# Expert-weight splitting rescheduled across ScalarE and VectorE, with the first expert tile started before the output projection ends

A Trainium2 kernel in raw Bass, reviewed for correctness before it was run.

## The reference

~~~python
import numpy as np
import jax
import jax.numpy as jnp
def _softmax(x, axis=-1):
    return jax.nn.softmax(x, axis=axis)
def _gelu(x):
    return jax.nn.gelu(x, approximate=True)
def _silu(x):
    return jax.nn.silu(x)
def _sigmoid(x):
    return jax.nn.sigmoid(x)
def _layernorm(x, axis=-1, eps=1e-05):
    m = jnp.mean(x, axis=axis, keepdims=True)
    v = jnp.var(x, axis=axis, keepdims=True)
    return (x - m) / jnp.sqrt(v + eps)
def _scatter_add(tgt, idx, src, axis=0):
    return tgt.at[idx].add(src)
def _segment_sum(src, seg, n):
    return jax.ops.segment_sum(src, seg, n)
kernel_name = 'mk_recurrent_d1_jaxref_r4_035958'
def setup_inputs(seed: int=0):
    np.random.seed(seed)
    _w = jnp.asarray
    def _L0_attn_setup():
        import jax, jax.numpy as jnp
        import numpy as np
        D_MODEL = 256
        N_HEADS = 16
        D_HEAD = D_MODEL // N_HEADS
        EPS = 1e-05
        @jax.custom_vjp
        def spike(x):
            return (x >= 0).astype(x.dtype)
        def _spike_fwd(x):
            return (spike(x), x)
        def _spike_bwd(x, g):
            return (g / (1.0 + (jnp.pi * x) ** 2),)
        spike.defvjp(_spike_fwd, _spike_bwd)
        def lif(x, v_th):
            return spike(x - v_th)
        def layer_norm(x, g, b):
            mu = jnp.mean(x, axis=-1, keepdims=True)
            var = jnp.mean((x - mu) ** 2, axis=-1, keepdims=True)
            return (x - mu) * jax.lax.rsqrt(var + EPS) * g + b
        def log_pe_bias(n_q, n_k):
            pos_q = jnp.arange(n_q)[:, None]
            pos_k = jnp.arange(n_k)[None, :]
            dist = jnp.abs(pos_q - pos_k).astype(jnp.float32)
            max_len = max(n_q, n_k)
            bias = jnp.ceil(jnp.log2((max_len - 1) / (dist + 1.0)))
            return jnp.maximum(bias, 0.0)
        key = jax.random.key(seed)
        ks = jax.random.split(key, 16)
        D = D_MODEL
        std = 1.0 / np.sqrt(D)
        inp = {'query': jax.random.normal(ks[0], (2, 512, D), dtype=jnp.float32), 'Wq': jax.random.normal(ks[1], (D, D), dtype=jnp.float32) * std, 'bq': jnp.zeros((D,), jnp.float32), 'Wk': jax.random.normal(ks[2], (D, D), dtype=jnp.float32) * std, 'bk': jnp.zeros((D,), jnp.float32), 'Wv': jax.random.normal(ks[3], (D, D), dtype=jnp.float32) * std, 'bv': jnp.zeros((D,), jnp.float32), 'Wo': jax.random.normal(ks[4], (D, D), dtype=jnp.float32) * std, 'bo': jnp.zeros((D,), jnp.float32), 'gq': jnp.ones((D,), jnp.float32), 'betaq': jnp.zeros((D,), jnp.float32), 'gk': jnp.ones((D,), jnp.float32), 'betak': jnp.zeros((D,), jnp.float32), 'gv': jnp.ones((D,), jnp.float32), 'betav': jnp.zeros((D,), jnp.float32), 'go': jnp.ones((D,), jnp.float32), 'betao': jnp.zeros((D,), jnp.float32), 'scale': jnp.asarray(np.sqrt(1.0 / D_HEAD), jnp.float32)}
        return inp
    _L0_attn_in = _L0_attn_setup()
    def _L0_ffn_setup():
        import jax, jax.numpy as jnp
        import numpy as np
        EPS = 1e-06
        N_EXPERTS = 8
        def _rms_norm(x, scale, eps=EPS):
            mean_sq = jnp.mean(x.astype(jnp.float32) ** 2, axis=-1, keepdims=True)
            s = scale.astype(jnp.float32) * jax.lax.rsqrt(mean_sq + eps)
            return x * s.astype(x.dtype)
        def _dist2(x, y):
            nx = jnp.sum(x ** 2, axis=-1)[..., :, None]
            ny = jnp.sum(y ** 2, axis=-1)[..., None, :]
            return nx + ny - 2.0 * (x @ y.T)
        key = jax.random.key(seed)
        ks = jax.random.split(key, 5)
        dim, hidden, E = (256, 512, N_EXPERTS)
        x = jax.random.normal(ks[0], (4, 512, dim), dtype=jnp.float32)
        scale = jnp.ones((dim,), dtype=jnp.float32)
        centroids = jax.random.normal(ks[1], (E, dim), dtype=jnp.float32)
        up_w = jax.random.normal(ks[2], (E, dim, hidden * 2), dtype=jnp.float32) * dim ** (-0.5)
        down_w = jax.random.normal(ks[3], (E, hidden, dim), dtype=jnp.float32) * hidden ** (-0.5)
        return {'x': x, 'scale': scale, 'centroids': centroids, 'up_w': up_w, 'down_w': down_w}
    _L0_ffn_in = _L0_ffn_setup()
    _d = {'L0_attn_query': _L0_attn_in['query'], 'L0_attn_Wq': _L0_attn_in['Wq'], 'L0_attn_bq': _L0_attn_in['bq'], 'L0_attn_Wk': _L0_attn_in['Wk'], 'L0_attn_bk': _L0_attn_in['bk'], 'L0_attn_Wv': _L0_attn_in['Wv'], 'L0_attn_bv': _L0_attn_in['bv'], 'L0_attn_Wo': _L0_attn_in['Wo'], 'L0_attn_bo': _L0_attn_in['bo'], 'L0_attn_gq': _L0_attn_in['gq'], 'L0_attn_betaq': _L0_attn_in['betaq'], 'L0_attn_gk': _L0_attn_in['gk'], 'L0_attn_betak': _L0_attn_in['betak'], 'L0_attn_gv': _L0_attn_in['gv'], 'L0_attn_betav': _L0_attn_in['betav'], 'L0_attn_go': _L0_attn_in['go'], 'L0_attn_betao': _L0_attn_in['betao'], 'L0_attn_scale': _L0_attn_in['scale'], 'L0_ffn_scale': _L0_ffn_in['scale'], 'L0_ffn_centroids': _L0_ffn_in['centroids'], 'L0_ffn_up_w': _L0_ffn_in['up_w'], 'L0_ffn_down_w': _L0_ffn_in['down_w']}
    _x0 = _d['L0_attn_query']
    _d['L0_attn_query'] = jax.random.normal(jax.random.fold_in(jax.random.key(seed), 1), (1, 4096, 256), dtype=_x0.dtype)
    del _x0
    return _d
def reference(L0_attn_query, L0_attn_Wq, L0_attn_bq, L0_attn_Wk, L0_attn_bk, L0_attn_Wv, L0_attn_bv, L0_attn_Wo, L0_attn_bo, L0_attn_gq, L0_attn_betaq, L0_attn_gk, L0_attn_betak, L0_attn_gv, L0_attn_betav, L0_attn_go, L0_attn_betao, L0_attn_scale, L0_ffn_scale, L0_ffn_centroids, L0_ffn_up_w, L0_ffn_down_w):
    def _L0_attn_ref(query, Wq, bq, Wk, bk, Wv, bv, Wo, bo, gq, betaq, gk, betak, gv, betav, go, betao, scale):
        import jax, jax.numpy as jnp
        import numpy as np
        D_MODEL = 256
        N_HEADS = 16
        D_HEAD = D_MODEL // N_HEADS
        EPS = 1e-05
        @jax.custom_vjp
        def spike(x):
            return (x >= 0).astype(x.dtype)
        def _spike_fwd(x):
            return (spike(x), x)
        def _spike_bwd(x, g):
            return (g / (1.0 + (jnp.pi * x) ** 2),)
        spike.defvjp(_spike_fwd, _spike_bwd)
        def lif(x, v_th):
            return spike(x - v_th)
        def layer_norm(x, g, b):
            mu = jnp.mean(x, axis=-1, keepdims=True)
            var = jnp.mean((x - mu) ** 2, axis=-1, keepdims=True)
            return (x - mu) * jax.lax.rsqrt(var + EPS) * g + b
        def log_pe_bias(n_q, n_k):
            pos_q = jnp.arange(n_q)[:, None]
            pos_k = jnp.arange(n_k)[None, :]
            dist = jnp.abs(pos_q - pos_k).astype(jnp.float32)
            max_len = max(n_q, n_k)
            bias = jnp.ceil(jnp.log2((max_len - 1) / (dist + 1.0)))
            return jnp.maximum(bias, 0.0)
        B, N, D = query.shape
        H, Dh = (N_HEADS, D_HEAD)
        Q = lif(layer_norm(query @ Wq.T + bq, gq, betaq), 1.0)
        K = lif(layer_norm(query @ Wk.T + bk, gk, betak), 1.0)
        V = lif(layer_norm(query @ Wv.T + bv, gv, betav), 1.0)
        Q = Q.reshape(B, N, H, Dh).transpose(0, 2, 1, 3)
        K = K.reshape(B, N, H, Dh).transpose(0, 2, 1, 3)
        V = V.reshape(B, N, H, Dh).transpose(0, 2, 1, 3)
        qk = jnp.einsum('bhld,bhmd->bhlm', Q, K)
        q_sum = Q.sum(-1, keepdims=True)
        k_sum = K.sum(-1, keepdims=True)
        hamming = q_sum + jnp.swapaxes(k_sum, 2, 3) - 2.0 * qk
        attn = Dh - hamming + log_pe_bias(N, N)[None, None]
        out = jnp.einsum('bhlm,bhmd->bhld', attn * scale, V)
        out = lif(out, 0.5)
        out = out.transpose(0, 2, 1, 3).reshape(B, N, D)
        out = lif(layer_norm(out @ Wo.T + bo, go, betao), 1.0)
        return out
    def _L0_ffn_ref(x, scale, centroids, up_w, down_w):
        import jax, jax.numpy as jnp
        import numpy as np
        EPS = 1e-06
        N_EXPERTS = 8
        def _rms_norm(x, scale, eps=EPS):
            mean_sq = jnp.mean(x.astype(jnp.float32) ** 2, axis=-1, keepdims=True)
            s = scale.astype(jnp.float32) * jax.lax.rsqrt(mean_sq + eps)
            return x * s.astype(x.dtype)
        def _dist2(x, y):
            nx = jnp.sum(x ** 2, axis=-1)[..., :, None]
            ny = jnp.sum(y ** 2, axis=-1)[..., None, :]
            return nx + ny - 2.0 * (x @ y.T)
        skip = x
        xn = _rms_norm(x, scale)
        ids = jnp.argmin(_dist2(xn, centroids), axis=-1)
        out = jnp.zeros_like(x)
        for e in range(N_EXPERTS):
            h = jnp.einsum('bsd,dh->bsh', xn, up_w[e])
            a, g = jnp.split(h, 2, axis=-1)
            y = jnp.einsum('bsh,hd->bsd', a * jax.nn.silu(g), down_w[e])
            out = jnp.where((ids == e)[..., None], y, out)
        return out + skip
    x = L0_attn_query
    xn = _layernorm(x, axis=-1)
    s = _L0_attn_ref(xn, L0_attn_Wq, L0_attn_bq, L0_attn_Wk, L0_attn_bk, L0_attn_Wv, L0_attn_bv, L0_attn_Wo, L0_attn_bo, L0_attn_gq, L0_attn_betaq, L0_attn_gk, L0_attn_betak, L0_attn_gv, L0_attn_betav, L0_attn_go, L0_attn_betao, L0_attn_scale)
    g = _silu(_L0_ffn_ref(xn, L0_ffn_scale, L0_ffn_centroids, L0_ffn_up_w, L0_ffn_down_w))
    x = x + s * g
    return x
_drawn_inputs = setup_inputs
def setup_inputs(seed=0):
    import zlib
    import numpy as np
    out = dict(_drawn_inputs(seed))
    spreads = {'L0_attn_bq': (0.0, 0.1),
     'L0_attn_bk': (0.0, 0.1),
     'L0_attn_bv': (0.0, 0.1),
     'L0_attn_bo': (0.0, 0.1),
     'L0_attn_gq': (1.0, 0.2),
     'L0_attn_betaq': (0.0, 0.1),
     'L0_attn_gk': (1.0, 0.2),
     'L0_attn_betak': (0.0, 0.1),
     'L0_attn_gv': (1.0, 0.2),
     'L0_attn_betav': (0.0, 0.1),
     'L0_attn_go': (1.0, 0.2),
     'L0_attn_betao': (0.0, 0.1),
     'L0_ffn_scale': (1.0, 0.2)}
    factors = {}
    for name, (base, spread) in spreads.items():
        noise = np.random.default_rng([zlib.crc32(name.encode()), seed]).standard_normal(out[name].shape)
        drawn = base * np.exp(spread * noise) if base else spread * noise
        out[name] = jnp.asarray(drawn.astype(out[name].dtype))
    for name, factor in factors.items():
        out[name] = (out[name] * factor).astype(out[name].dtype)
    return out
~~~

## The kernel before

This version passed the check below.

Parts that the change does not touch are left out, as marked.

~~~python
from contextlib import ExitStack
import concourse.bass as bass
from concourse import mybir
ALU = mybir.AluOpType
ACT = mybir.ActivationFunctionType
AX = mybir.AxisListType
F32 = mybir.dt.float32
F32R = mybir.dt.float32r
BF16 = mybir.dt.bfloat16
I32 = mybir.dt.int32
U16 = mybir.dt.uint16
P = 128
N = 4096
D = 256
DC = D // P
NT = N // P
E = 8
HID = 512
HC = HID // P
ST = NT + E - 1
PAD = 16
CH = 4
CT = CH * P
NCH = NT // CH
YW = 3 * D + E
ROWA = 2 * D + 1
LN_EPS = 1e-5
RMS_EPS = 1e-6
G_, B_, BETA_, FS_, SCALE_ = 0, 8, 16, 24, 26
NV = 27
C_NEAR, C_TRI, C_PICK, C_SCAN, C_HEAD, C_SUM, C_END = 0, 384, 640, 896, 1024, 1152, 1280
SPLITS = {4: [(0, 0), (0, 1), (1, 0)], 5: [(1, 1), (5, 0), (6, 0)], 6: [(7, 0), (2, 0)], 7: [(7, 1), (2, 1), (3, 0), (3, 1)],
          8: [(6, 1), (4, 0), (4, 1), (5, 1)]}
SPLIT_ORDER = [unit for c in sorted(SPLITS) for unit in SPLITS[c]]
BY_POOL = [(7, 1)]
def build(nc, x, wq, wk, wv, wo, vectors, centroids, up_w, down_w, consts, blocks, eye, out):
    with ExitStack() as ctx:
        sem = lambda name: ctx.enter_context(nc.semaphore(name))
        block_arena = [(nc.sbuf_base + 63) // 64 * 64]
        def place(name, shape, dt, at=None):
            size = 4 if dt in (F32, F32R, I32) else 2
            for n in shape[1:]:
                size *= n
            size = (size + 31) // 32 * 32
            if at is None:
                at = block_arena[0]
                block_arena[0] += size
            return nc.alloc_sbuf_tensor_at(name, shape, dt, offset=at), at
        up_raw, at_up = place("up_raw", [P, E, DC, 2 * HID], F32)
        up_lo, _ = place("up_lo", [P, E, DC, 2 * HID], F32R, at=at_up)
        down_sb, at_down = place("down_sb", [P, E, HC, D], F32)
        xs, _ = place("xs", [P, NT, D], F32, at=at_up)
# ... lines 53 to 56 left out
        sgn_row, _ = place("sgn_row", [P, 4, D], F32, at=at_down + 26880)
        up_hi, at_hi = place("up_hi", [P, E, DC, 2 * HID], F32R)
        block_arena[0] = at_hi + 8 * DC * HID
        assert (PAD * 2 * D, at_hi % 64) == (8 * DC * HID, 0)
# ... lines 61 to 66 left out
        a_sp = [place(f"a_sp{k}", [P, DC, CT], F32R, at=at_w + 4096 * k)[0] for k in range(2)]
        s_out = [place(f"s_out{k}", [P, CH, D], BF16, at=at_w + 8192 + 2048 * k)[0] for k in range(2)]
        assert at_w2 + 4 * DC * YW - at_w >= 12288
        wo_hi, _ = place("wo_hi", [P, DC, D], F32R)
# ... lines 71 to 153 left out
        bank = [ctx.enter_context(nc.psum_tensor(f"bank{k}", [P, 512], F32)) for k in range(8)]
        rows_a = nc.dram_tensor("rows_a", (N, ROWA), F32, kind="Internal").ap()
        rows_s = nc.dram_tensor("rows_s", (N, D), BF16, kind="Internal").ap()
        slots = nc.dram_tensor("slots", (ST * P, 1), I32, kind="Internal").ap()
# ... lines 158 to 177 left out
        row_put = [sem(f"row_put{k}") for k in range(4)]
        qk_done, v_done, squared, rs_done = sem("qk_done"), sem("v_done"), sem("squared"), sem("rs_done")
        spiked, dots_done, var_n, st_n = sem("spiked"), sem("dots_done"), sem("var_n"), sem("st_n")
        inv_n, nx_done, table_read = sem("inv_n"), sem("nx_done"), sem("table_read")
        sums_done, qt_done, qt_kept = sem("sums_done"), sem("qt_done"), sem("qt_kept")
        hot_done, ranks_done, pos_done, none_put, id_put, ids_back = (
            sem("hot_done"), sem("ranks_done"), sem("pos_done"), sem("none_put"), sem("id_put"), sem("ids_back"))
        m_done, cvec_done, sv_done = sem("m_done"), sem("cvec_done"), sem("sv_done")
        at_done, at_spiked, wo_done, wo_sq, wo_rs, s_made = (sem("at_done"), sem("at_spiked"), sem("wo_done"),
                                                            sem("wo_sq"), sem("wo_rs"), sem("s_made"))
        s_put = [sem(f"s_put{k}") for k in range(2)]
        got_a, got_s = ([sem(f"{name}{k}") for k in range(4)] for name in ("got_a", "got_s"))
        sent = [sem(f"sent{k}") for k in range(4)]
        ext_done, ext_kept, up_done, gate_done, act_done = (sem("ext_done"), sem("ext_kept"), sem("up_done"),
                                                          sem("gate_done"), sem("act_done"))
        raw_scaled = sem("raw_scaled")
        up_high, up_split, pool_split, ext_high = sem("up_high"), sem("up_split"), sem("pool_split"), sem("ext_high")
        hid_high, d_high, d_low = sem("hid_high"), sem("d_high"), sem("d_low")
        eht_done, eht_kept, down_done, z_done, g_done, sg_done, o_done = (
            sem("eht_done"), sem("eht_kept"), sem("down_done"), sem("z_done"), sem("g_done"), sem("sg_done"), sem("o_done"))
        def after(eng, s, count):
            if not isinstance(count, int) or count > 0:
                eng.wait_ge(s, count)
        def tile_of(buffer, t):
            return buffer[:, bass.ds(t, 1), :].rearrange("p a n -> p (a n)")
        def chain(eng, s):
            count = [0]
            def step(ins):
                count[0] += 1
                ins.then_inc(s, 1)
                eng.wait_ge(s, count[0])
            return step
        block = ctx.enter_context(nc.Block())
        @block.sync
        def _(sp):
# ... lines 213 to 238 left out
            for e in range(E):
                sp.dma_start(up_raw[:, e, :, :], up_w[e].rearrange("(c p) n -> p c n", p=P)).then_inc(up_loaded, 16)
            for c in range(NCH):
                if c == 5:
                    sp.wait_ge(id_put, 16 * NT)
                    sp.dma_start(slot_id[:, :], slots.rearrange("(s p) a -> p (s a)", p=P),
                                 allow_slow_non_contiguous=True).then_inc(ids_back, 16)
                sp.wait_ge(s_made, CH * (c + 1))
                sp.dma_start(rows_s[c * CT:(c + 1) * CT, :].rearrange("(t p) n -> p t n", p=P),
                             s_out[c % 2][:, :, :]).then_inc(s_put[c % 2], 16)
        @block.tensor
        def _(pe):
# ... lines 251 to 257 left out
            pe.wait_ge(vec_kept, 1)
            pe.matmul(bank[5][:, 0:8], mean_w[:, :], vc[:, B_:B_ + 8], start=True, stop=True).then_inc(bias_mean, 1)
            for p in range(4):
                pe.wait_ge(ld_w[p], 16)
# ... lines 262 to 360 left out
            def attend(k, i):
                c = k + 2 * i
                pe.wait_ge(blk_ready, 16)
                for h in range(DC):
# ... lines 365 to 368 left out
                    for part in (m_hi, m_lo):
                        pe.matmul(ps[:, :], part[:, hs], q_t[:, h, bass.ds(c * CT, CT)], start=False, stop=False)
                    for j in range(-1, CH + 1):
                        a, b = max(0, j - 1), min(CH, j + 2)
                        pe.matmul(ps[:, a * P:b * P], tile_of(v_sp, CH * c + (PAD + j))[:, hs],
                                  near[:, (a - j + 1) * P:(b - j + 1) * P], start=False, stop=False)
                    for b in range(CH):
                        for n, d in enumerate((2, 4, 8, 16)):
                            for side in range(2):
                                at = PAD + b + (d if side else -d)
                                last = pe.matmul(ps[:, b * P:(b + 1) * P], tile_of(v_sp, CH * c + at)[:, hs],
                                                 tri[:, side, :], start=False,
                                                 stop=(b == CH - 1 and n == 3 and side == 1))
                    last.then_inc(at_done, 1)
            def project_out(k, i):
                c, s = k + 2 * i, k % 2
                pe.wait_ge(at_spiked, DC * (c + 1))
                for pair in range(2):
                    ps = bank[2 + 2 * s + pair]
                    after(pe, s_made, CH * (c - 2) + 2 * pair + 2)
                    for n in range(2):
                        tl = 2 * pair + n
                        o = ps[:, n * D:(n + 1) * D]
                        for m, w in enumerate((wo_hi, wo_lo)):
                            for h in range(DC):
                                pe.matmul(o, a_sp[s][:, h, tl * P:(tl + 1) * P], w[:, h, :],
                                          start=(m == 0 and h == 0), stop=False)
                        last = pe.matmul(o, b_pick[0:96, :], b_row[0:96, 3 * D:4 * D], start=False, stop=True)
                    last.then_inc(wo_done, 1)
# ... lines 398 to 401 left out
            pe.matmul(bank[6][:, NT * E:2 * NT * E], ones16[:, :], hot16[:, :, :], start=True, stop=True) \
                .then_inc(ranks_done, 1)
            for k in range(1, 4):
                attend(k, 0)
                project_out(k - 1, 0)
            with pe.Fori(0, NCH // 2 - 2) as i:
                for k in range(4, 6):
                    attend(k, i)
                    project_out(k - 1, i)
            project_out(NCH - 1, 0)
            def turn_rows(k, i):
                s = k + 4 * i
                pe.wait_ge(got_a[k % 4], 16 * (k // 4 + i + 1))
                after(pe, ext_kept, s)
                for c in range(DC):
                    last = pe.transpose(bank[4][:, c * P:(c + 1) * P], row_a[k % 4][:, c * P:(c + 1) * P], ident[:, :])
                last.then_inc(ext_done, 1)
            def turn_hidden(k, i):
                s = k + 4 * i
                pe.wait_ge(act_done, s + 1)
                after(pe, eht_kept, s)
                for c in range(HC):
                    last = pe.transpose(bank[5][:, c * P:(c + 1) * P], e_h[k % 2][:, c * P:(c + 1) * P], ident[:, :])
                last.then_inc(eht_done, 1)
            def expert_up(k, i, e):
                s = k + 4 * i
                pe.wait_ge(ext_high, s + 1)
                after(pe, act_done, s)
                hi, lo = (w[:, bass.ds(e, 1), :, :].rearrange("p a c n -> p (a c) n") for w in (up_hi, up_lo))
                for half in (1, 0):
                    for n, (left, w) in enumerate(((e_xh, hi), (e_xh, lo), (e_xl, hi))):
                        if half == 1 and n == 2:
                            pe.wait_ge(ext_kept, s + 1)
                        for c in range(DC):
                            last = pe.matmul(bank[2 + half][:, :], left[k % 2][:, c, :],
                                             w[:, c, half * HID:(half + 1) * HID],
                                             start=(n == 0 and c == 0), stop=(n == 2 and c == DC - 1))
                    last.then_inc(up_done, 1)
            def expert_down(k, i):
                s = k + 4 * i
                after(pe, z_done, s - 1)
                for n, (left, w) in enumerate(((e_hh, d_hi), (e_hl, d_hi), (e_hh, d_lo))):
                    if n == 0:
                        pe.wait_ge(d_high, s + 1)
                        pe.wait_ge(hid_high, s + 1)
                    else:
                        pe.wait_ge((eht_kept, d_low)[n - 1], s + 1)
                    for c in range(HC):
                        last = pe.matmul(bank[k % 2][:, 0:D], left[k % 2][:, c, :], w[:, c, :],
                                         start=(n == 0 and c == 0), stop=(n == 2 and c == HC - 1))
                last.then_inc(down_done, 1)
            def step_c(k, i):
                if k < ST:
                    e = pe.value_load(expert[0:1, bass.ds(k + 4 * i, 1)], min_val=0, max_val=E - 1)
                    turn_rows(k, i)
                if 0 <= k - 2 < ST:
                    expert_down(k - 2, i)
                if 0 <= k - 1 < ST:
                    turn_hidden(k - 1, i)
                if k < ST:
                    expert_up(k, i, e)
            pe.wait_ge(pos_done, 2)
            pe.wait_ge(s_made, NT)
            pe.wait_ge(up_split, 2 * E - len(BY_POOL))
            pe.wait_ge(pool_split, len(BY_POOL))
            for k in range(4):
                step_c(k, 0)
            with pe.Fori(0, (ST - 4) // 4) as i:
                for k in range(4, 8):
                    step_c(k, i)
            for k in range(ST // 4 * 4, ST + 2):
                step_c(k, 0)
        @block.scalar
        def _(act):
            act.dma_start(cst[:, :].bitcast(U16), consts).then_inc(ld_c, 16)
            act.dma_start(ident[:, :], eye).then_inc(ld_c, 16)
            act.dma_start(vec_raw[:, :], vectors).then_inc(ld_c, 16)
            act.dma_start(cen_raw[:, :], centroids).then_inc(ld_c, 16)
            act.wait_ge(consts_set, 5)
            act.activation(junk[0][:, 0:1], ones16[:, 0:1], ACT.Silu).then_inc(table_read, 1)
# ... lines 482 to 492 left out
            for h in range(2):
                last = act.activation(sgn_row[:, 2 * h:2 * h + 2, :].rearrange("p a n -> p (a n)"), bank[6 + h][:, :],
                                      ACT.Copy)
            last.then_inc(sgn_kept, 1)
            act.wait_ge(rows_made, 2)
            for h in range(2):
                last = act.activation(thr[:, 512 * h:512 * h + 512], bank[4 + h][:, :], ACT.Copy)
            last.then_inc(thr_kept, 1)
            normalize(0, 0)
            act.wait_ge(w_centred, 1)
            act.activation(w_hi[:, :, :], w_cen[:, :, 0:YW], ACT.Copy).then_inc(w_high, 1)
            act.activation(wo_hi[:, :, :], w_cen[:, :, YW:YW + D], ACT.Copy).then_inc(w_high, 1)
            act.wait_ge(rows_made, 3)
            for h in range(2):
                last = act.activation(b_row[0:96, 512 * h:512 * h + 512], bank[4 + h][0:96, :], ACT.Copy)
            last.then_inc(b_kept, 1)
            def step_a(k, i):
                t, s = k + 4 * i, k % 2
                if k < NT:
                    act.wait_ge(xt_done, t + 1)
                    act.activation(x_hi[s][:, :, :], bank[s][:, 0:D].rearrange("p (c n) -> p c n", c=DC),
                                   ACT.Copy).then_inc(hi_done, 1)
                if k + 1 < NT:
                    normalize(k + 1, i)
                if k >= 1:
# ... lines 518 to 521 left out
                    for n in range(3):
                        if n == 2:
                            act.wait_ge(v_done, u + 1)
                        after(act, squared, 3 * (u - 1) + n + 1)
                        src = bank[2 + su][:, n * D:(n + 1) * D] if n < 2 else bank[4 + su][:, 0:D]
                        act.activation(junk[n][:, :], src, ACT.Square,
                                       accum_out=tile_of(ss, u)[:, n:n + 1]).then_inc(squared, 1)
                    act.wait_ge(sq_done, u + 1)
                    after(act, nx_done, u)
                    act.activation(junk[3][:, :], sq[su][:, :], ACT.Square,
                                   accum_out=tile_of(dots, u)[:, E:E + 1]).then_inc(nx_done, 1)
# ... lines 533 to 539 left out
            def squares_out(k, i):
                c, s = k + 2 * i, k % 2
                for pair in range(2):
                    act.wait_ge(wo_done, 2 * c + pair + 1)
                    for n in range(2):
                        m = 2 * pair + n
                        after(act, wo_sq, CH * (c - 1) + m + 1)
                        act.activation(junk[m][:, :], bank[2 + 2 * s + pair][:, n * D:(n + 1) * D], ACT.Square,
                                       accum_out=ss_out(c, m)).then_inc(wo_sq, 1)
            def ss_out(c, n):
                return ss[:, bass.ds(c * CH + n, 1), 3:4].rearrange("p a b -> p (a b)")
            def high_parts(c):
                for e, half in SPLITS[c]:
                    act.activation(up_hi[:, e, half, :], up_raw[:, e, half, :], ACT.Copy,
                                   scale=vc[:, FS_ + half:FS_ + half + 1]).then_inc(up_high, 1)
            for c in range(NCH):
                squares_out(c % 2, c // 2)
                if c == 3:
                    act.wait_ge(up_loaded, 16 * E)
                    act.wait_ge(pos_done, 2)
                    act.wait_ge(none_put, 16)
                if c + 1 in SPLITS and c < NCH - 1:
                    act.wait_ge(at_done, DC * (c + 1) if c + 1 < 7 else DC * NCH)
                    high_parts(c + 1)
            high_parts(NCH)
            def step_c(k, i):
                s, b = k + 4 * i, k % 2
                if k < ST:
                    act.wait_ge(ext_done, s + 1)
                    after(act, up_done, 2 * (s - 1))
                    act.activation(e_xh[b][:, :, :], bank[4][:, 0:D].rearrange("p (c n) -> p c n", c=DC),
                                   ACT.Copy).then_inc(ext_high, 1)
                if 0 <= k - 1 < ST:
                    e = act.value_load(expert[0:1, bass.ds(s - 1, 1)], min_val=0, max_val=E - 1)
                if 0 <= k - 1 < ST:
                    after(act, down_done, s - 1)
                    act.activation(d_hi[:, :, :], down_sb[:, bass.ds(e, 1), :, :].rearrange("p a c n -> p (a c) n"),
                                   ACT.Copy).then_inc(d_high, 1)
                if k >= 2:
                    act.wait_ge(z_done, s - 1)
                    act.activation(e_z[b][:, :], e_z[b][:, :], ACT.Silu).then_inc(g_done, 1)
                if 0 <= k - 1 < ST:
                    act.wait_ge(eht_done, s)
                    act.activation(e_hh[1 - b][:, :, :], bank[5][:, :].rearrange("p (c n) -> p c n", c=HC),
                                   ACT.Copy).then_inc(hid_high, 1)
                if k < ST:
                    act.wait_ge(up_done, 2 * s + 1)
                    after(act, eht_done, s - 1)
                    act.activation(e_h[b][:, :], bank[3][:, :], ACT.Silu,
                                   scale=row_a[k % 4][:, D:D + 1]).then_inc(gate_done, 1)
            act.wait_ge(down_loaded, 16 * E)
            for k in range(4):
# ... lines 592 to 598 left out
        def _(dve):
            V = nc.vector
# ... lines 601 to 607 left out
            def stats(k, i, part):
# ... lines 609 to 617 left out
                if part == 2:
                    dve.wait_ge(aggr_done, t + 1)
                    V.tensor_scalar(into[:, 0:1], v, LN_EPS, None, ALU.add).then_inc(var_n, 1)
                    V.tensor_scalar(neg_mean[:, bass.ds(t, 1)], m, -1.0, None, ALU.mult)
                if part == 3:
                    dve.wait_ge(var_n, t + 1)
                    V.reciprocal(inv_var[:, bass.ds(t, 1)], into[:, 0:1]).then_inc(inv_n, 1)
                if part == 4:
                    dve.wait_ge(inv_n, t + 1)
                    V.tensor_scalar(into[:, 1:2], v, inv_var[:, bass.ds(t, 1)], RMS_EPS, ALU.mult,
                                    ALU.add).then_inc(stats_done, 1)
            def low_part(k, i):
                t, s = k + 4 * i, k % 2
                dve.wait_ge(hi_done, t + 1)
                V.tensor_tensor(x_lo[s][:, :, :], bank[s][:, 0:D].rearrange("p (c n) -> p c n", c=DC),
                                x_hi[s][:, :, :].bitcast(F32), ALU.subtract).then_inc(lo_done, 1)
            dve.wait_ge(vec_turned, 1)
            step(V.tensor_copy(small[:, 48:64], bank[4][:, 64:80]))
            V.tensor_copy(vc[:, :], bank[4][:, 0:NV]).then_inc(vec_kept, 1)
            dve.wait_ge(vec_kept, 1)
            gain, beta = vc[:, G_:G_ + 8], vc[:, BETA_:BETA_ + 8]
            mag, inv, dead = (small[:, 8 * n:8 * n + 8] for n in (1, 2, 4))
            step(V.tensor_scalar(sgn, gain, 0.0, 2.0, ALU.is_ge, ALU.mult))
            step(V.tensor_tensor(small[:, 64:80], small[:, 48:64], small[:, 48:64], ALU.mult))
            V.tensor_scalar(sgn, sgn, -1.0, None, ALU.add).then_inc(cols_made, 1)
            for c in range(DC):
                V.tensor_scalar(w_cen[:, c, 3 * D:YW], small[:, 48 + E * c:56 + E * c],
# ... lines 645 to 654 left out
            step(V.tensor_tensor(lim, lim, dead, ALU.subtract))
            V.tensor_scalar(lim, lim, 1.0 / 16, None, ALU.mult).then_inc(cols_made, 1)
            for p in range(4):
                dve.wait_ge(w_turned, p + 1)
# ... lines 659 to 691 left out
            V.tensor_tensor(wo_lo[:, :, :], w_cen[:, :, YW:YW + D], wo_hi[:, :, :].bitcast(F32),
                            ALU.subtract).then_inc(setup_done, 1)
            low_part(0, 0)
            for part in range(5):
# ... lines 696 to 745 left out
            step(V.tensor_copy(m_hi[:, :], m_f[:, :]))
            V.tensor_tensor(m_lo[:, :], m_f[:, :], m_hi[:, :], ALU.subtract).then_inc(m_done, 1)
            scale = vc[:, SCALE_:SCALE_ + 1]
            dve.wait_ge(cvec_done, 1)
# ... lines 750 to 753 left out
            A, B, HOT = ra[:, :, :], rb[:, :, :], hot[:, :, :]
# ... lines 755 to 770 left out
            def attention_spikes(k, i):
                c, s = k + 2 * i, k % 2
                after(dve, wo_done, 2 * (c - 1))
                for h in range(DC):
                    dve.wait_ge(at_done, DC * c + h + 1)
                    V.tensor_scalar(a_sp[s][:, h, :], bank[h][:, :], scale, thr2[:, h:h + 1], ALU.mult,
                                    ALU.is_ge).then_inc(at_spiked, 1)
# ... lines 778 to 782 left out
            step(last)
            step(V.tensor_tensor(A, B, A, ALU.subtract))
            step(V.tensor_copy(r8[:, 0, :], rb[:, NT - 1, :]))
            step(V.tensor_tensor(A, bank[6][:, 0:NT * E].rearrange("p (t e) -> p t e", e=E), A, ALU.add))
# ... lines 787 to 790 left out
            step(V.tensor_tensor_scan(r8[:, 2, :], ones32[:, 0:E], r8[:, 1, :], 0.0, ALU.mult, ALU.add))
            step(V.tensor_tensor(r8[:, 3, :], r8[:, 2, :], r8[:, 1, :], ALU.subtract))
            step(V.tensor_scalar(r8[:, 3, :], r8[:, 3, :], float(P), None, ALU.mult))
            step(V.tensor_tensor(A, A, over_t(r8[:, 3, :]), ALU.add))
            step(V.tensor_tensor(A, A, HOT, ALU.mult))
# ... lines 796 to 799 left out
            step(V.tensor_reduce(tex[:, :], tcmp[:, :, :], AX.X, ALU.add))
            V.tensor_scalar(expert[:, :], tex[:, :], float(E - 1), None, ALU.min).then_inc(pos_done, 1)
            def output_spikes(k, i):
                c, s = k + 2 * i, k % 2
                if c >= 2:
                    dve.wait_ge(s_put[s], 16 * (c // 2))
                for pair in range(2):
                    dve.wait_ge(wo_rs, 2 * c + pair + 1)
                    for n in range(2):
                        tl = 2 * pair + n
                        V.scalar_tensor_tensor(s_out[s][:, tl, :], bank[2 + 2 * s + pair][:, n * D:(n + 1) * D],
                                               tile_of(rs, c * CH + tl)[:, 3:4], thr[:, 3 * D:4 * D],
                                               ALU.mult, ALU.is_ge).then_inc(s_made, 1)
            def low_parts(c):
                for e, half in SPLITS[c]:
                    if (e, half) not in BY_POOL:
                        dve.wait_ge(up_high, SPLIT_ORDER.index((e, half)) + 1)
                        V.scalar_tensor_tensor(up_lo[:, e, half, :], up_raw[:, e, half, :],
                                               vc[:, FS_ + half:FS_ + half + 1], up_hi[:, e, half, :].bitcast(F32),
                                               ALU.mult, ALU.subtract).then_inc(up_split, 1)
            for c in range(1, NCH):
                attention_spikes(c % 2, c // 2)
                output_spikes((c - 1) % 2, (c - 1) // 2)
                if c in SPLITS:
                    low_parts(c)
            output_spikes((NCH - 1) % 2, NCH // 2 - 1)
            low_parts(NCH)
            def step_c(k, i):
                s, b = k + 4 * i, k % 2
                if k < ST:
                    dve.wait_ge(ext_high, s + 1)
                    after(dve, up_done, 2 * (s - 1))
                    V.tensor_tensor(e_xl[b][:, :, :], bank[4][:, 0:D].rearrange("p (c n) -> p c n", c=DC),
                                    e_xh[b][:, :, :].bitcast(F32), ALU.subtract).then_inc(ext_kept, 1)
                if 0 <= k - 1 < ST:
                    e = dve.value_load(expert[0:1, bass.ds(s - 1, 1)], min_val=0, max_val=E - 1)
                if 0 <= k - 2 < ST:
                    dve.wait_ge(down_done, s - 1)
                    after(dve, sg_done, s - 3)
                    V.tensor_tensor(e_z[b][:, :], bank[b][:, 0:D], row_a[(k - 2) % 4][:, 0:D], ALU.add).then_inc(z_done, 1)
                if 0 <= k - 1 < ST:
                    dve.wait_ge(d_high, s)
                    V.tensor_tensor(d_lo[:, :, :], down_sb[:, bass.ds(e, 1), :, :].rearrange("p a c n -> p (a c) n"),
                                    d_hi[:, :, :].bitcast(F32), ALU.subtract).then_inc(d_low, 1)
                    dve.wait_ge(hid_high, s)
                    V.tensor_tensor(e_hl[1 - b][:, :, :], bank[5][:, :].rearrange("p (c n) -> p c n", c=HC),
                                    e_hh[1 - b][:, :, :].bitcast(F32), ALU.subtract).then_inc(eht_kept, 1)
                if 0 <= k - 2 < ST:
                    dve.wait_ge(g_done, s - 1)
# ... lines 849 to 853 left out
                    dve.wait_ge(sg_done, s - 1)
                    V.tensor_tensor(o[:, :], o[:, :], row_a[(k - 2) % 4][:, D + 1:2 * D + 1], ALU.add).then_inc(o_done, 1)
                if k < ST:
                    dve.wait_ge(gate_done, s + 1)
                    dve.wait_ge(up_done, 2 * s + 2)
                    V.scalar_tensor_tensor(e_h[b][:, :], bank[2][:, :], row_a[k % 4][:, D:D + 1], e_h[b][:, :],
                                           ALU.mult, ALU.mult).then_inc(act_done, 1)
            for k in range(4):
# ... lines 862 to 868 left out
        def _(pool):
            G = nc.gpsimd
            step = chain(pool, pool_n)
            def held(s, count):
                after(pool, s, count)
                pool.sem_inc(pool_passed, 1)
            G.iota(none[:, :], [[0, P]], base=N, channel_multiplier=0).then_inc(none_made, 1)
            G.memset(eps3[:, :], D * LN_EPS)
# ... lines 877 to 883 left out
            last.then_inc(pads_cleared, 1)
            pool.wait_ge(ld_c, 16 * 4)
            G.tensor_scalar(neg16[:, :], sum_rows[:, 0:2], -16.0, None, ALU.mult).then_inc(neg_made, 1)
            def inverse_stds(pair):
                held(stats_done, 2 * (pair + 1))
# ... lines 889 to 917 left out
            for pair in range(3):
                inverse_stds(pair)
            pool.wait_ge(ny_kept, 2)
            for k in range(4):
                step_a(k, 0, True)
            with pool.Fori(0, NT // 4 - 3) as i:
                for k in range(4, 8):
                    step_a(k, i, True)
            for k in range(NT - 8, NT + 1):
                step_a(k, 0, k < NT - 6)
            def number(c0, c1):
                for t in range(c0, c1):
                    G.indirect_dma_start(slots, bass.IndirectOffsetOnAxis(ap=pos[:, t:t + 1], axis=0),
                                         ids[:, t:t + 1], None, bounds_check=ST * P - 1,
                                         oob_is_err=False).then_inc(id_put, 16)
            def norms_out(k, i):
                c = k + 2 * i
                for pair in range(2):
                    of = lambda buffer: buffer[:, bass.ds(c * CH + 2 * pair, 2), 3:4].rearrange("p a b -> p (a b)")
                    held(wo_sq, CH * c + 2 * pair + 2)
                    held(wo_rs, 2 * c + pair - 1)
                    G.tensor_tensor(pv[:, pair, 0:2], of(ss), eps3[:, 0:2], ALU.add).then_inc(out_n, 1)
                    held(out_n, 2 * c + pair + 1)
                    G.tensor_tensor(of(rs), pv[:, pair, 0:2], half_neg[:, 0, :], ALU.pow).then_inc(wo_rs, 1)
            for k in range(4):
                pool.wait_ge(row_put[k], 16 * NT // 4)
            pool.wait_ge(xt_done, NT)
            for k in range(4):
                G.memset(row_a[k][:, :], 0.0)
                last = G.memset(row_s[k][:, :], 0.0)
            last.then_inc(rows_clear, 1)
            def gather_a(k, i):
                s = k + 4 * i
                if k >= 4:
                    held(got_a[k % 4], 16 * (k // 4 + i))
                    held(got_s[k % 4], 16 * (k // 4 + i))
                G.tensor_copy(from_id[k % 4][:, :], slot_id[:, bass.ds(s, 1)]).then_inc(from_n, 1)
                held(from_n, s + 1)
                held(o_done, s - 3)
                G.indirect_dma_start(row_a[k % 4][:, :], None, rows_a,
                                     bass.IndirectOffsetOnAxis(ap=from_id[k % 4][:, :], axis=0),
                                     bounds_check=N - 1, oob_is_err=False).then_inc(got_a[k % 4], 16)
            def gather_s(k):
                G.indirect_dma_start(row_s[k % 4][:, :], None, rows_s,
                                     bass.IndirectOffsetOnAxis(ap=from_id[k % 4][:, :], axis=0),
                                     bounds_check=N - 1, oob_is_err=False).then_inc(got_s[k % 4], 16)
            def gather(k, i):
                gather_a(k, i)
                gather_s(k)
            def low_part(e, half):
                pool.wait_ge(up_high, SPLIT_ORDER.index((e, half)) + 1)
                raw = up_raw[:, e, half, :]
                G.tensor_scalar(raw, raw, vc[:, FS_ + half:FS_ + half + 1], None, ALU.mult).then_inc(raw_scaled, 1)
                pool.wait_ge(raw_scaled, BY_POOL.index((e, half)) + 1)
                G.tensor_tensor(up_lo[:, e, half, :], raw, up_hi[:, e, half, :].bitcast(F32),
                                ALU.subtract).then_inc(pool_split, 1)
            pool.wait_ge(pos_done, 1)
            pool.wait_ge(none_put, 16)
            done = 0
            for c in range(NCH):
                if c < 6:
                    upto = min(NT, 5 + 6 * c)
                    number(done, upto)
                    done = upto
                if c == 6:
                    pool.wait_ge(ids_back, 16)
                    pool.wait_ge(x_copied, 16 * NT // 4)
                    pool.wait_ge(rows_clear, 1)
                    for k in range(4):
                        gather_a(k, 0)
                if c == NCH - 1:
                    low_part(*BY_POOL[0])
                norms_out(c % 2, c // 2)
            for k in range(2):
                pool.wait_ge(s_put[k], 16 * NCH // 2)
            for k in range(4):
                gather_s(k)
            def scatter(k, i):
                s = k + 4 * i
                if k >= 4:
                    held(sent[k % 4], 16 * (k // 4 + i))
                G.tensor_copy(to_id[k % 4][:, :], slot_id[:, bass.ds(s, 1)]).then_inc(to_n, 1)
                held(to_n, s + 1)
                held(o_done, s + 1)
                G.indirect_dma_start(out, bass.IndirectOffsetOnAxis(ap=to_id[k % 4][:, :], axis=0),
                                     e_o[k % 4][:, :], None, bounds_check=N - 1,
                                     oob_is_err=False).then_inc(sent[k % 4], 16)
            for k in range(4, 8):
                gather(k, 0)
                scatter(k - 4, 0)
            with pool.Fori(0, (ST - 11) // 4) as i:
                for k in range(8, 12):
                    gather(k, i)
# ... lines 1011 to 1016 left out
            for k in range(4):
                pool.wait_ge(sent[k], 16 * ((ST - k + 3) // 4))
_NAMES = {"x": "L0_attn_query", "wq": "L0_attn_Wq", "wk": "L0_attn_Wk", "wv": "L0_attn_Wv", "wo": "L0_attn_Wo",
          "centroids": "L0_ffn_centroids", "up_w": "L0_ffn_up_w", "down_w": "L0_ffn_down_w"}
_VECTORS = ["L0_attn_gq", "L0_attn_gk", "L0_attn_gv", "L0_attn_go", "L0_attn_bq", "L0_attn_bk", "L0_attn_bv",
            "L0_attn_bo", "L0_attn_betaq", "L0_attn_betak", "L0_attn_betav", "L0_attn_betao", "L0_ffn_scale"]
def _shape_constants():
    import numpy as np
    def bias(dist):
        n = dist + 1
        level = 12 - np.floor(np.log2(n)).astype(np.int64)
        return np.where(n >= N - 1, 0, level)
    a, b = np.arange(P)[None, :], np.arange(P)[:, None]
    col = np.arange(3 * P)[None, :]
    near = bias(np.abs(col - P - b))
    tri = np.stack([(a - b <= -2), (b - a <= -2)], 1).reshape(P, 2 * P)
# ... lines 1033 to 1060 left out
def kernel(**inputs):
# ... lines 1062 to 1073 left out
    args = [nc.dram_tensor(f"in_{k}", arrays[k].shape, _mybir.dt.from_np(arrays[k].dtype), kind="ExternalInput").ap()
            for k in order]
    out = nc.dram_tensor("out_x", (N, D), F32, kind="ExternalOutput").ap()
# ... lines 1077 to 1080 left out
~~~

## The change

The change takes GpSimd out of the up-weight split and lets the expert phase start sooner. ScalarE and VectorE fill `up_hi` and `up_lo` in an order that finishes experts 0 to 7 in turn, and TensorE waits with `up_ready` only for the expert that a tile uses. The row transposes move from bank 4 to bank 7, so the first tile can be turned and its high part taken while the last output chunk is still being normalised. The last two weight pieces are split after that first tile has been turned.

~~~diff
--- before.py
+++ after.py
@@ -28,12 +28,11 @@
 RMS_EPS = 1e-6
 G_, B_, BETA_, FS_, SCALE_ = 0, 8, 16, 24, 26
 NV = 27
 C_NEAR, C_TRI, C_PICK, C_SCAN, C_HEAD, C_SUM, C_END = 0, 384, 640, 896, 1024, 1152, 1280
-SPLITS = {4: [(0, 0), (0, 1), (1, 0)], 5: [(1, 1), (5, 0), (6, 0)], 6: [(7, 0), (2, 0)], 7: [(7, 1), (2, 1), (3, 0), (3, 1)],
-          8: [(6, 1), (4, 0), (4, 1), (5, 1)]}
+SPLITS = {4: [(0, 0), (0, 1), (1, 0)], 5: [(1, 1), (5, 0), (6, 0)], 6: [(7, 0), (2, 0)],
+          7: [(2, 1), (3, 0), (3, 1)], 8: [(4, 0), (4, 1), (5, 1)], 9: [(6, 1), (7, 1)]}
 SPLIT_ORDER = [unit for c in sorted(SPLITS) for unit in SPLITS[c]]
-BY_POOL = [(7, 1)]
 def build(nc, x, wq, wk, wv, wo, vectors, centroids, up_w, down_w, consts, blocks, eye, out):
     with ExitStack() as ctx:
         sem = lambda name: ctx.enter_context(nc.semaphore(name))
         block_arena = [(nc.sbuf_base + 63) // 64 * 64]
@@ -189,10 +188,9 @@
         got_a, got_s = ([sem(f"{name}{k}") for k in range(4)] for name in ("got_a", "got_s"))
         sent = [sem(f"sent{k}") for k in range(4)]
         ext_done, ext_kept, up_done, gate_done, act_done = (sem("ext_done"), sem("ext_kept"), sem("up_done"),
                                                           sem("gate_done"), sem("act_done"))
-        raw_scaled = sem("raw_scaled")
-        up_high, up_split, pool_split, ext_high = sem("up_high"), sem("up_split"), sem("pool_split"), sem("ext_high")
+        up_high, up_ready, ext_high = sem("up_high"), sem("up_ready"), sem("ext_high")
         hid_high, d_high, d_low = sem("hid_high"), sem("d_high"), sem("d_low")
         eht_done, eht_kept, down_done, z_done, g_done, sg_done, o_done = (
             sem("eht_done"), sem("eht_kept"), sem("down_done"), sem("z_done"), sem("g_done"), sem("sg_done"), sem("o_done"))
         def after(eng, s, count):
@@ -413,19 +411,24 @@
                 s = k + 4 * i
                 pe.wait_ge(got_a[k % 4], 16 * (k // 4 + i + 1))
                 after(pe, ext_kept, s)
                 for c in range(DC):
-                    last = pe.transpose(bank[4][:, c * P:(c + 1) * P], row_a[k % 4][:, c * P:(c + 1) * P], ident[:, :])
+                    last = pe.transpose(bank[7][:, c * P:(c + 1) * P], row_a[k % 4][:, c * P:(c + 1) * P], ident[:, :])
                 last.then_inc(ext_done, 1)
             def turn_hidden(k, i):
                 s = k + 4 * i
+                if k == 0:
+                    pe.wait_ge(s_made, NT)
                 pe.wait_ge(act_done, s + 1)
                 after(pe, eht_kept, s)
                 for c in range(HC):
                     last = pe.transpose(bank[5][:, c * P:(c + 1) * P], e_h[k % 2][:, c * P:(c + 1) * P], ident[:, :])
                 last.then_inc(eht_done, 1)
             def expert_up(k, i, e):
                 s = k + 4 * i
+                if k == 0:
+                    pe.wait_ge(s_made, NT - CH)
+                pe.wait_ge(up_ready, e + 1)
                 pe.wait_ge(ext_high, s + 1)
                 after(pe, act_done, s)
                 hi, lo = (w[:, bass.ds(e, 1), :, :].rearrange("p a c n -> p (a c) n") for w in (up_hi, up_lo))
                 for half in (1, 0):
@@ -460,11 +463,8 @@
                     turn_hidden(k - 1, i)
                 if k < ST:
                     expert_up(k, i, e)
             pe.wait_ge(pos_done, 2)
-            pe.wait_ge(s_made, NT)
-            pe.wait_ge(up_split, 2 * E - len(BY_POOL))
-            pe.wait_ge(pool_split, len(BY_POOL))
             for k in range(4):
                 step_c(k, 0)
             with pe.Fori(0, (ST - 4) // 4) as i:
                 for k in range(4, 8):
@@ -552,24 +552,33 @@
                 for e, half in SPLITS[c]:
                     act.activation(up_hi[:, e, half, :], up_raw[:, e, half, :], ACT.Copy,
                                    scale=vc[:, FS_ + half:FS_ + half + 1]).then_inc(up_high, 1)
             for c in range(NCH):
+                if c == NCH - 2:
+                    act.wait_ge(at_done, DC * NCH)
+                    high_parts(c + 1)
                 squares_out(c % 2, c // 2)
                 if c == 3:
                     act.wait_ge(up_loaded, 16 * E)
                     act.wait_ge(pos_done, 2)
                     act.wait_ge(none_put, 16)
-                if c + 1 in SPLITS and c < NCH - 1:
-                    act.wait_ge(at_done, DC * (c + 1) if c + 1 < 7 else DC * NCH)
+                if 3 <= c < NCH - 2:
+                    act.wait_ge(at_done, DC * (c + 1))
                     high_parts(c + 1)
-            high_parts(NCH)
+                if c == NCH - 2:
+                    high_parts(c + 2)
+            def turned_high(k, i):
+                s = k + 4 * i
+                act.wait_ge(ext_done, s + 1)
+                after(act, up_done, 2 * (s - 1))
+                act.activation(e_xh[k % 2][:, :, :], bank[7][:, 0:D].rearrange("p (c n) -> p c n", c=DC),
+                               ACT.Copy).then_inc(ext_high, 1)
+            turned_high(0, 0)
+            high_parts(NCH + 1)
             def step_c(k, i):
                 s, b = k + 4 * i, k % 2
-                if k < ST:
-                    act.wait_ge(ext_done, s + 1)
-                    after(act, up_done, 2 * (s - 1))
-                    act.activation(e_xh[b][:, :, :], bank[4][:, 0:D].rearrange("p (c n) -> p c n", c=DC),
-                                   ACT.Copy).then_inc(ext_high, 1)
+                if 0 < k < ST:
+                    turned_high(k, i)
                 if 0 <= k - 1 < ST:
                     e = act.value_load(expert[0:1, bass.ds(s - 1, 1)], min_val=0, max_val=E - 1)
                 if 0 <= k - 1 < ST:
                     after(act, down_done, s - 1)
@@ -811,27 +820,35 @@
                                                tile_of(rs, c * CH + tl)[:, 3:4], thr[:, 3 * D:4 * D],
                                                ALU.mult, ALU.is_ge).then_inc(s_made, 1)
             def low_parts(c):
                 for e, half in SPLITS[c]:
-                    if (e, half) not in BY_POOL:
-                        dve.wait_ge(up_high, SPLIT_ORDER.index((e, half)) + 1)
-                        V.scalar_tensor_tensor(up_lo[:, e, half, :], up_raw[:, e, half, :],
-                                               vc[:, FS_ + half:FS_ + half + 1], up_hi[:, e, half, :].bitcast(F32),
-                                               ALU.mult, ALU.subtract).then_inc(up_split, 1)
+                    dve.wait_ge(up_high, SPLIT_ORDER.index((e, half)) + 1)
+                    last = V.scalar_tensor_tensor(up_lo[:, e, half, :], up_raw[:, e, half, :],
+                                                  vc[:, FS_ + half:FS_ + half + 1],
+                                                  up_hi[:, e, half, :].bitcast(F32), ALU.mult, ALU.subtract)
+                    if half == 1:
+                        last.then_inc(up_ready, 1)
             for c in range(1, NCH):
                 attention_spikes(c % 2, c // 2)
+                if c == NCH - 1:
+                    low_parts(c)
                 output_spikes((c - 1) % 2, (c - 1) // 2)
-                if c in SPLITS:
+                if c in SPLITS and c < NCH - 1:
                     low_parts(c)
+            low_parts(NCH)
             output_spikes((NCH - 1) % 2, NCH // 2 - 1)
-            low_parts(NCH)
+            def turned_low(k, i):
+                s = k + 4 * i
+                dve.wait_ge(ext_high, s + 1)
+                after(dve, up_done, 2 * (s - 1))
+                V.tensor_tensor(e_xl[k % 2][:, :, :], bank[7][:, 0:D].rearrange("p (c n) -> p c n", c=DC),
+                                e_xh[k % 2][:, :, :].bitcast(F32), ALU.subtract).then_inc(ext_kept, 1)
+            turned_low(0, 0)
+            low_parts(NCH + 1)
             def step_c(k, i):
                 s, b = k + 4 * i, k % 2
-                if k < ST:
-                    dve.wait_ge(ext_high, s + 1)
-                    after(dve, up_done, 2 * (s - 1))
-                    V.tensor_tensor(e_xl[b][:, :, :], bank[4][:, 0:D].rearrange("p (c n) -> p c n", c=DC),
-                                    e_xh[b][:, :, :].bitcast(F32), ALU.subtract).then_inc(ext_kept, 1)
+                if 0 < k < ST:
+                    turned_low(k, i)
                 if 0 <= k - 1 < ST:
                     e = dve.value_load(expert[0:1, bass.ds(s - 1, 1)], min_val=0, max_val=E - 1)
                 if 0 <= k - 2 < ST:
                     dve.wait_ge(down_done, s - 1)
@@ -963,15 +980,8 @@
                                      bounds_check=N - 1, oob_is_err=False).then_inc(got_s[k % 4], 16)
             def gather(k, i):
                 gather_a(k, i)
                 gather_s(k)
-            def low_part(e, half):
-                pool.wait_ge(up_high, SPLIT_ORDER.index((e, half)) + 1)
-                raw = up_raw[:, e, half, :]
-                G.tensor_scalar(raw, raw, vc[:, FS_ + half:FS_ + half + 1], None, ALU.mult).then_inc(raw_scaled, 1)
-                pool.wait_ge(raw_scaled, BY_POOL.index((e, half)) + 1)
-                G.tensor_tensor(up_lo[:, e, half, :], raw, up_hi[:, e, half, :].bitcast(F32),
-                                ALU.subtract).then_inc(pool_split, 1)
             pool.wait_ge(pos_done, 1)
             pool.wait_ge(none_put, 16)
             done = 0
             for c in range(NCH):
@@ -984,10 +994,8 @@
                     pool.wait_ge(x_copied, 16 * NT // 4)
                     pool.wait_ge(rows_clear, 1)
                     for k in range(4):
                         gather_a(k, 0)
-                if c == NCH - 1:
-                    low_part(*BY_POOL[0])
                 norms_out(c % 2, c // 2)
             for k in range(2):
                 pool.wait_ge(s_put[k], 16 * NCH // 2)
             for k in range(4):
~~~

## The check

The check is the build for the chip, then a run in the instruction-level simulator with its race detector on. The run must end, and the outputs must be finite and agree with the reference within bounds. The ways it can end:

A. it passes
B. a data race: two accesses to the same memory (SBUF, PSUM or DRAM) that nothing orders, a PSUM bank conflict among them
C. a semaphore race: a wait that different increments can meet, or an increment or clear that is not ordered with a wait and can change what the wait sees
D. deadlock or hang: instructions wait on each other for ever, whether the build finds the cycle, the simulator stops, or the run times out
E. NaN or inf turns up in an output or on the way
F. wrong values: finite, but they differ from the reference by more than the check allows
G. a read of memory that was never written or still holds another tile's data, or an access out of bounds
H. the build refuses the kernel: no space, an operand or instruction that the hardware rules do not allow, or a check of the builder such as low-precision accumulation
I. the chip stops the program with an error

## The review, before the run

**Split order and `up_ready`.** `SPLIT_ORDER` still holds 16 units. Its second halves run (0,1), (1,1), (2,1), (3,1), (4,1), (5,1), (6,1), (7,1), and every (e,0) precedes its (e,1). VectorE therefore makes 8 increments, and count e+1 means experts 0..e are complete in `up_lo`. `up_hi` is covered through `dve.wait_ge(up_high, SPLIT_ORDER.index((e, half)) + 1)`. The (e,0) writes carry no increment of their own. A later increment of the same engine covers them, as `neg_mean` and the two-copy `last.then_inc(sgn_kept, 1)` already rely on. Only VectorE increments `up_ready`. The wait value `e + 1` is a register expression, like the loop-index waits already present.

**Calls.** ScalarE runs `high_parts` for 4, 5, 6 (c = 3..5), 7 and 8 (c = 6), then 9. VectorE runs `low_parts` for 4, 5, 6, 7, 8, 9. Each set runs once and in the same order.

**Memory under `up_hi`.** The arena restarts one expert into `up_hi`, so attention buffers lie under it. The old release order fits `v_sp` (64 tiles of 512 bytes) under experts 1–4 and `q_t` under experts 5–6. For example, (2,0) is tiles 16–23, which are dead at `at_done` 12. Units (2,1), (3,0), (3,1), (4,0), (4,1) and (5,1) now run earlier relative to `squares_out`, but all follow `act.wait_ge(at_done, DC * NCH)`, the last attention read. (6,1) and (7,1) run after `squares_out` of chunk 7. The early (5,0) and (6,0) beside late (5,1) and (6,1) match `q_t` chunks 0–3 against 4–7. `a_sp` cannot sit in expert 7, because (7,0) was already written while `a_sp` was live.

**PSUM.**
- Banks 2 and 3 last held chunk 6. `pe.wait_ge(s_made, NT - CH)` is 28, which is `output_spikes` of chunks 0..6, and the squares precede it through `wo_sq` and `wo_rs`.
- Bank 5 held part of chunk 7; `turn_hidden(0)` waits for `s_made` 32.
- Banks 0 and 1 are released by `at_spiked` 16 inside `project_out(NCH - 1, 0)`.
- Bank 7 is not used by the visible attention or projection code. Earlier setup readers precede the attention spikes, and TensorE has waited for those.
- Reuse of bank 7 waits on `ext_kept`, which follows both the ScalarE and the VectorE read.

**Deadlock.** At c = 6 ScalarE waits for `at_done` 16 before `squares_out(6)`. TensorE runs attend(7) before project_out(6), and attend(7) needs only VectorE work for chunks up to 6. That work needs `up_high` up to 6 and the squares of chunk 4, all issued already. VectorE's `low_parts(7)` needs `up_high` 11, issued before `squares_out(6)`. `low_parts(8)` needs 14, issued before `squares_out(7)`. `turned_low(0)` needs `ext_high` 1, which needs `got_a[0]`; GpSimd gathers it at its c = 6, before the last two norms. Even if tile 0 used expert 7, `up_ready` 8 comes from `low_parts(9)`, whose last need from TensorE is `turn_rows(0)`, already issued before that wait.

**Early SBUF use.** `expert_up(0)` waits for `ext_kept` 1 before its first `up_done`. VectorE issues that after `output_spikes` of chunk 7, so `e_h`, `d_hi` and the rest still follow `s_made` 32. `e_xh[0]` is now written earlier. At that moment chunk 7 still uses `thr`, `rs`, `ss`, `s_out` and perhaps `junk`. The placement of `e_xh` is not visible. An overlap with `s_out` would already have raced with the store DMA. The shape matches `x_hi`, which is dead after the first phase. This is the place that deserves the least trust.

**Other checks.** Tile 0 is excluded from both `step_c` bodies by `0 < k < ST`, so `ext_high` and `ext_kept` still count one per tile. The arithmetic of (7,1) is the same product and subtraction. The visible uses of the three removed semaphores are gone.

A 84%, B 8%, C 1%, D 3%, E 0.5%, F 1.5%, G 1%, H 1%, I 0%.

Forecast: A

## The result

The version passed the check.

## Why

The run passed. That decides that no race, stall or wrong value was reported on the check's inputs. The reasons below come from the code; no broken variant was run.

**`up_ready` as a prefix count.** Only VectorE increments it, and only for `if half == 1:`. The second halves stand in `SPLIT_ORDER` in the order of experts 0 to 7, and each (e,0) stands earlier than its (e,1). Count e+1 therefore means that experts 0 to e are whole in `up_lo`. It also covers `up_hi`, because VectorE waits for `SPLIT_ORDER.index((e, half)) + 1` on `up_high`.

Incrementing on first halves would break this: their order is 0, 1, 5, 6, 7, 2, 3, 4. So would leaving (7,1) on GpSimd with the same semaphore, because a count of 7 could then include expert 7 and miss expert 6.

**PSUM, now that the start barrier is gone.** `project_out` uses `bank[2 + 2 * s + pair]`. Chunk 6 has s = 0 and holds banks 2 and 3. Chunk 7 has s = 1 and holds banks 4 and 5.

- Tile 0's transposes could have overwritten chunk 7 in bank 4 before it was read, so `turn_rows` now writes `bank[7]`.
- Its up products go to `bank[2 + half]`, banks 2 and 3, after `pe.wait_ge(s_made, NT - CH)`. That is 28, the last spike of chunk 6. A value of 24 would have let the products start while chunk 6 was still being read.
- `turn_hidden` writes bank 5 and waits for all 32.
- In bank 7, `after(pe, ext_kept, s)` holds the next transpose. VectorE reads the bank only after `ext_high`, so both readers are finished by then.

ScalarE's early read of bank 7 for `sgn_row` precedes its squares in program order. TensorE has waited on `s_made`, which depends on those squares.

**Progress.** In ScalarE's code, `act.wait_ge(at_done, DC * NCH)` stands before `squares_out(6)`. In TensorE's code, `attend(7)` stands before `project_out(6)`. The spikes of chunk 7 on VectorE need `wo_done` 12, which is chunks 0 to 5. `output_spikes` of chunk 5 needs squares that ScalarE issued in its previous trip. No visible wait in attention of chunk 7 depends on squares of chunk 6.

VectorE's sets 7 and 8 need `up_high` up to 11 and 14. ScalarE issues set 7 before `squares_out(6)` and set 8 before `squares_out(7)`. Set 9 follows tile 0's split on both engines. From TensorE that split waits for `turn_rows(0)`, which TensorE issues before its wait on `up_ready`.

**Early SBUF writes.** In `expert_up` the first `up_done` follows `pe.wait_ge(ext_kept, s + 1)`. VectorE gives that after `output_spikes` of chunk 7, so `e_h[0]` cannot be written earlier. Of the tile buffers that ScalarE fills, only `e_xh[0]` can be written beside the last chunk's spikes; ScalarE's set 9 of `up_hi` can be written then too. By then ScalarE has passed `wo_done` 16 in `squares_out(7)`, so `a_sp` is dead.

**Tile counts.** `if 0 < k < ST:` keeps tile 0 from being split twice, so `ext_high` and `ext_kept` stay at one per tile.

**Not settled.** The addresses of `e_xh`, `v_sp` and `q_t` stand in lines left out, as do some waits of `attend` and any further use of bank 7 before the expert phase. That `e_xh[0]` lies clear of `thr`, and that every buffer under `up_hi` is dead when its piece is written, rest on the pass; which buffer lies under which expert is not shown. Whether the new order is faster is not shown.

## On a chip

The Trainium skill's PSUM page says two engines on one bank and quadrant at the same time raise an error and can spoil data, so the closer overlap on banks 2, 3, 5 and 7 rests on these same waits at real timings. No chip run is shown, and neither is any timing.

## The review in hindsight

The forecast was right. Two steps decided it. One was the bank count, which gave chunk 6 banks 2 and 3 and chunk 7 banks 4 and 5, and so explained `NT - CH`, the full wait in `turn_hidden` and the move to bank 7. The other was the walk through ScalarE's trip at c = 6 against TensorE's order of `attend(7)` before `project_out(6)`, which closed the likeliest deadlock.

Two arguments were thinner than they read. "Earlier setup readers precede the attention spikes" quotes no line. The ScalarE read of bank 7 for `sgn_row` is better closed by ScalarE's own order and the chain from its squares to `s_made`. The statement that `v_sp` lies under experts 1–4 and `q_t` under 5–6 is an inference from sizes and the old release order, since the addresses are left out.

The review was right to name the placement of `e_xh` as the least trusted place and to keep its largest doubt on a race.

## What to carry to other kernels

When one barrier at the head of a phase is replaced by finer waits, list every bank and buffer that the phase touches, each copy of a double buffer included, and find the last earlier reader and writer of each, with the wait value worked out as a number. When one counter stands for "items 0 to e are ready", check that a single engine increments it and that completion follows item order. When a wait moves earlier on one engine, follow what its holder still needs from that engine's later code.
